# A change to a kernel

A Trainium2 kernel in raw Bass. Each change is traced through the code before it is run; then its result is given, and at the end why.

## The inputs

From the reference program:

~~~python
kernel_name = 'mk_macaron_d2_jaxref_r8_340bd6'
~~~

The reference program's inputs, by name, type and shape:

~~~text
L0_attn_x: float32 [2, 512, 256]
L0_attn_W_in: float32 [1024, 256]
L0_attn_conv_w: float32 [512, 4]
L0_attn_conv_b: float32 [512]
L0_attn_W_x: float32 [160, 512]
L0_attn_W_dt: float32 [512, 128]
L0_attn_b_dt: float32 [512]
L0_attn_A_log: float32 [512, 16]
L0_attn_Dp: float32 [512]
L0_attn_W_out: float32 [256, 512]
L0_ffn_W1: float32 [1024, 256]
L0_ffn_W2: float32 [256, 1024]
L0_ffn_W3: float32 [1024, 256]
L1_attn_Wq: float32 [256, 256]
L1_attn_bq: float32 [256]
L1_attn_Wk: float32 [256, 256]
L1_attn_bk: float32 [256]
L1_attn_Wv: float32 [256, 256]
L1_attn_bv: float32 [256]
L1_attn_Wo: float32 [256, 256]
L1_attn_bo: float32 [256]
L1_ffn_gate_w: float32 [8, 256]
L1_ffn_w1: float32 [8, 256, 176]
L1_ffn_w2: float32 [8, 176, 256]
L1_ffn_w3: float32 [8, 256, 176]
L1_ffn_sw1: float32 [256, 176]
L1_ffn_sw2: float32 [176, 256]
L1_ffn_sw3: float32 [256, 176]
~~~

## The kernel

This version passes the check below. Parts that the changes do not touch are left out, as marked.

~~~python
import concourse.bass as bass
from concourse import mybir
from contextlib import ExitStack
import numpy as np
F32 = mybir.dt.float32
BF16 = mybir.dt.bfloat16
F32R = mybir.dt.float32r
ALU = mybir.AluOpType
ACT = mybir.ActivationFunctionType
AX = mybir.AxisListType
P = 128
NB, T, D = 2, 512, 256
# ... lines 13 to 15 left out
DI, DS, DTR, DCONV = 512, 16, 128, 4
EC = DI // P
# ... lines 18 to 30 left out
TILE_AT = [0, 512, 1024, 512 + TILE_COLS[1]]
PT_COLS = sum(TILE_COLS)
# ... lines 33 to 36 left out
B_BANK, C_BANK = 0, 1
# ... lines 38 to 42 left out
HEAD = 4
# ... lines 44 to 48 left out
FFN0, MAMBA, FFN1, MOE0, ATTN, MOE1 = range(6)
# ... lines 50 to 59 left out
CB = {"ident": (0, 128), "mask_q": (128, 256), "mask_k": (256, 384), "pick": (384, 416),
      "expert": (416, 416 + RC * P), "zero": (416 + RC * P, 416 + RC * P + 512)}
CB_COLS = 416 + RC * P + 512
def build(nc, x, W_in, conv_w, conv_b, W_x, W_dt, b_dt, A_log, Dp, W_out, W1, W2, W3, Wq, bq, Wk, bk,
          Wv, bv, Wo, bo, gate_w, w1, w2, w3, sw1, sw2, sw3, const_f, const_b, aux_q, aux_k, out):
    ctx = ExitStack()
    with ctx:
# ... lines 67 to 69 left out
            return ctx.enter_context(nc.semaphore(name))
        x_tok = sb("x_tok", NB * TC * D)
        xn_tok = sb("xn_tok", TC * D)
        xnT = sb("xnT", 2 * NB * DC * T, F32R)
        xnT_hi, xnT_lo = xnT[:, 0:NB * DC * T], xnT[:, NB * DC * T:]
        cf, cb = sb("cf", CF_COLS), sb("cb", CB_COLS, BF16)
        cols = sb("cols", 128)
        stats = sb("stats", 64)
        gated = sb("gated", 2 * T)
        route = sb("route", 1024)
        gateT = sb("gateT", 2 * DC * NE, F32R)
        sigT = sb("sigT", T)
        combT = sb("combT", T, BF16)
        ones_row = sb("ones_row", P)
        bo_row = sb("bo_row", D)
        with nc.sbuf_tensor("shared", [P, SHARED], F32) as shared:
            pass
        with nc.sbuf_tensor("below_moe_raw", [P, MOE_RAW_AT], F32), \
                nc.sbuf_tensor("moe_raw", [P, MOE_RAW_WORDS], F32) as moe_raw:
            pass
        weights_r = sb("weights_r", WORK_AT, F32R)
        work_r = sb("work_r", SHARED - WORK_AT, F32R)
# ... lines 92 to 97 stand in the diff
        def cut(region, at, n, dt=F32):
            words = n // 2 if dt == BF16 else n
            v = region[:, at:at + words]
            return (v.bitcast(dt) if dt == BF16 else v), at + words
        def halves(at, n):
            t, off = (weights_r, 0) if at < WORK_AT else (work_r, WORK_AT)
            return (t[:, at - off:at - off + n], t[:, at - off + n:at - off + 2 * n]), at + 2 * n
        def const_of(t, table, name):
            return t[:, table[name][0]:table[name][1]]
        ident, hadamard, lower = (const_of(cf, CF, n) for n in ("ident", "hadamard", "lower"))
        ident_b, mask_q, mask_k, pick, expert_b, zero_b = (
            const_of(cb, CB, n) for n in ("ident", "mask_q", "mask_k", "pick", "expert", "zero"))
        c_convw = cols[:, 0:16]
        c_convb, c_bdt, c_D = cols[:, 16:20], cols[:, 20:24], cols[:, 24:28]
        c_bq, c_bk, c_bv = cols[:, 28:30], cols[:, 30:32], cols[:, 32:34]
        minus_one = cols[:, 48:49]
        c_A = cols[:, 64:128]
        W2T, a = halves(0, FM * D)
        W1T, a = halves(a, DC * FH)
        W3T, a = halves(a, DC * FH)
        WinT, a = halves(a, DC * 2 * DI)
        WxdT, a = cut(shared, a, EC * DTR)
# ... lines 120 to 133 left out
        assert a <= ATTN_W_AT
        assert all(MM * D + m * P >= 2 * FM * D for m in MOE_ORDER[:2])
        w2_lo, a = cut(work_r, RING * 2 * T, MM * D)
        moe_end = WORK_AT + a
        raw = {}
        a = WORK_AT
        for name, n in (("W1", 2048), ("W3", 2048), ("Win", 2048), ("Wx", 512), ("Wxb", 512), ("Wdt", 512),
                        ("Wout", 1024), ("Wq", 512), ("Wk", 512), ("Wv", 512), ("Wo", 512),
                        ("gate", 256), ("vec", 128)):
            raw[name], a = cut(shared, a, n)
        w2_raw, a = cut(shared, a, DC * FH)
        w2_mix, a = cut(shared, a, DC * FH)
        w2_raw2, a = cut(shared, a, DC * FH)
        xc, a = cut(shared, WORK_AT, EC * T)
        zs, a = cut(shared, a, EC * T)
        delta, a = cut(shared, a, EC * T)
        dx, a = cut(shared, a, EC * T)
        dbx, a = cut(shared, a, 4 * 2 * T)
        hst, a = cut(shared, a, 2 * 2 * T)
        hc, a = cut(shared, a, 4 * 2 * T)
        assert a <= SHARED
        dtT = dbx[:, 7 * T:8 * T]
# ... lines 156 to 161 stand in the diff
        q_stack, a = cut(shared, 0, NH * T, BF16)
        k_stack, a = cut(shared, a, NH * T, BF16)
        v_tok, a = cut(shared, a, TC * D)
        q32, a = cut(shared, a, DC * T)
        k32, a = cut(shared, a, DC * T)
        v32, a = cut(shared, a, DC * T)
        q_parts, a = cut(shared, a, 3 * DC * T, BF16)
        k_parts, a = cut(shared, a, 3 * DC * T, BF16)
        m_all, a = cut(shared, a, NH * TC)
        m_rest, a = cut(shared, a, NH * TC)
        m_parts, a = cut(shared, a, 3 * NH * TC, BF16)
        m_rows, a = cut(shared, a, HALVES * P, BF16)
        w2_end = 4 * DC * MH + MM * D
        o_four, a = cut(shared, max(a, w2_end), T)
        o_tok, a = cut(shared, a, TC * D)
        recip, a = cut(shared, a, 16)
        assert a <= ATTN_W_AT
        v_four, a = cut(shared, WORK_AT, TC * 4 * 32)
        pT, a = cut(shared, a, 2 * PT_COLS)
        assert a <= moe_end
        oT, a = cut(shared, moe_end, DC * T)
        assert a <= MOE_RAW_AT
        def part_of(parts, c, i):
            return parts[:, (c * 3 + i) * T:(c * 3 + i + 1) * T]
        ld = {n: sem("ld_" + n) for n in ("x0", "x1", "const", "W1", "W3", "W2", "Win", "Wx", "Wdt", "Wout", "attn",
                                          "cols", "gate", "vec", "moe", "bo", "aux")}
        prep_tr, prep_ev, prep_low = sem("prep_tr"), sem("prep_ev"), sem("prep_low")
        rest_tr, rest_ev, rest_low = sem("rest_tr"), sem("rest_ev"), sem("rest_low")
        w2_mixed, w2_up, w2_ev, had_up, had_ev = (sem(n) for n in ("w2_mixed", "w2_up", "w2_ev", "had_up", "had_ev"))
        had_hi, moe_hi, moe_split = sem("had_hi"), sem("moe_hi"), sem("moe_split")
        col_ready, a_ready = sem("col_ready"), sem("a_ready")
        var_ready, sd_ready = sem("var_ready"), sem("sd_ready")
        xn_done, xnT_tr = sem("xn_done"), sem("xnT_tr")
        xnT_high, xnT_ev = sem("xnT_high"), sem("xnT_ev")
        down_done, resid_done = sem("down_done"), sem("resid_done")
        dve_chain = sem("dve_chain")
        stored = sem("stored")
        def stage_sems(stage, names):
            return {n: sem(f"s{stage}_{n}") for n in names}
        S = {}
        for st in (FFN0, FFN1):
            S[st] = stage_sems(st, ("up", "silu", "prod", "high", "hid", "used"))
        for st in (MOE0, MOE1):
# ... lines 205 to 211 stand in the diff
        def tap_at(b, c, tap):
            return b * len(TAPS) + (TAPS.index((c, tap)) + 1)
        S[ATTN] = stage_sems(ATTN, ("qkv", "cast", "rest", "v_ev", "vt", "vtok", "wroteq0", "wroteq1", "wrotek0",
                                    "wrotek1", "stacked0", "stacked1", "stacked2", "stacked3", "s1", "max",
                                    "mparts", "mt", "mrows", "mwrote0", "mwrote1", "mstacked0", "mstacked1",
                                    "s2", "p", "v4", "av", "o4", "ot", "otok", "oT_up", "oT", "rc"))
        CAST = {n: i + 1 for i, n in enumerate(("k32", "k_hi", "q_hi", "k_mid", "q_mid", "k_lo", "q_lo"))}
        REST = {n: i + 1 for i, n in enumerate(("q32", "k_1", "q_1", "k_2", "q_2"))}
        def cast_at(b, c, name):
            return b * (DC * len(CAST)) + (c * len(CAST) + CAST[name])
        def rest_at(b, c, name):
# ... lines 223 to 229 stand in the diff
            for h in HEADED[name]:
                eng.sem_inc(h, HEAD)
        def over_batches(eng, body, peeled=False):
            if peeled:
                body(0)
                body(1)
            else:
                with eng.Fori(0, NB) as b:
                    body(b)
        def add_softplus(eng, c, link, wait_for_log):
            pos, low = sp_pos[c], sp_low[c]
            dt_, x_, o = (t[:, c * T:(c + 1) * T] for t in (delta, xc, dx))
            link(eng.tensor_tensor(low, low, dt_, ALU.subtract))
            link(eng.tensor_tensor(low, pos, low, ALU.subtract))
            wait_for_log()
            link(eng.tensor_tensor(dt_, low, o, ALU.add))
            return eng.tensor_tensor(o, dt_, x_, ALU.mult)
        class TensorProgram:
            def __init__(self, pe):
                self.pe = pe
            def prepare(self):
                pe = self.pe
# ... lines 252 to 261 left out
            def transpose_group(self, o, group):
                for at, width, src in group:
                    last = nc.tensor.transpose(o[0:src.shape[1], at:at + width], src, ident[0:width, 0:width])
# ... lines 265 to 301 left out
            def norm_transpose(self, k, ch, at=7):
                pe = self.pe
                pe.wait_ge(xn_done, k)
                if at == 7:
                    pe.wait_ge(xnT_ev, 2 * (k - 1) + ch)
                for tc in range(TC):
                    last = nc.tensor.transpose(bank(at)[:, tc * P:(tc + 1) * P],
                                               xn_tok[:, tc * D + ch * P:tc * D + (ch + 1) * P], ident[:, :])
                last.then_inc(xnT_tr, 1)
# ... lines 311 to 313 left out
            def input_product(self, o, w, at, rows, stride, b):
                for k in range(DC):
                    cols_ = slice(k * stride + at, k * stride + at + rows)
                    x_ = bass.ds(b * DC * T + k * T, T)
# ... lines 318 to 335 left out
            def down_chunk(self, s, b, count, p, rows, w2, at):
                self.pe.wait_ge(s["hid"], HEAD + b * count + p + 1)
                hi, lo = ring[p % RING]
                for tc in range(TC):
                    t = slice(tc * P, (tc + 1) * P)
                    last = self.product(bank(5 + tc // 2)[:, (tc % 2) * D:(tc % 2 + 1) * D],
                                        (hi[0:rows, t], lo[0:rows, t]),
                                        (w2[0][0:rows, at:at + D], w2[1][0:rows, at:at + D]),
                                        False, p == count - 1 and tc % 2 == 1)
                last.then_inc(s["used"] if p < count - 1 else down_done, 1)
            def ffn(self, st, b):
                pe, s, it = self.pe, S[st], 2 * st + b
                preparing = st == FFN0 and b == 0
                pe.wait_ge(xnT_ev, 2 * it + 2)
                for m in range(FM + 2):
# ... lines 351 to 358 left out
                    if m in (FM - 1, FM):
# ... lines 360 to 362 left out
                        self.norm_transpose(it + 2, m - (FM - 1), at=(7, 4)[m - (FM - 1)])
# ... lines 364 to 373 left out
            def moe(self, st, b):
                pe, s, it = self.pe, S[st], 2 * st + b
# ... lines 376 to 420 left out
            def mamba(self, b):
                pe, s, it = self.pe, S[MAMBA], 2 * MAMBA + b
# ... lines 423 to 425 left out
                pe.wait_ge(rest_ev, len(PREP_REST))
                pe.wait_ge(rest_low, REST_LOWS[-1])
                pe.wait_ge(xnT_ev, 2 * it + 2)
                for c in range(2 * EC):
                    if c == EC + 1:
                        pe.wait_ge(resid_done, HEAD + it)
                    if c == 2 * EC - 1:
                        for k in range(EC):
                            pe.wait_ge(s["xc"], b * EC + k + 1)
                            last = project(bank(0), WxdT, DTR, k)
                        last.then_inc(s["dt"], 1)
                    self.input_product(bank(c), WinT, c * P, P, 2 * DI, b).then_inc(s["xp"] if c < EC else s["z"], 1)
                pe.wait_ge(s["dtT"], b + 1)
                for c in SOFTPLUS_ORDER:
                    if 2 + c >= EC:
                        pe.wait_ge(s["zs"], b * EC + 2 + c - EC + 1)
                    nc.tensor.matmul(bank(2 + c), WdtT[:, c * P:(c + 1) * P], dtT, start=True, stop=True)\
                        .then_inc(s["dl"], 1)
                for k in range(EC):
                    last = project(bank(1), WxbT, 96, k)
                last.then_inc(s["bc"], 1)
                def broadcast_b(half, n):
# ... lines 448 to 457 stand in the diff
                        last = nc.tensor.matmul(bank(SUM_BANKS[j]), ident[:, :],
                                                hc[:, slot * 2 * T + j * T:slot * 2 * T + (j + 1) * T],
                                                start=False, stop=stop)
                    last.then_inc(s["ys"], 1)
                def open_sums():
                    for j in range(2):
                        nc.tensor.matmul(bank(SUM_BANKS[j]), ident_b[:, :], zero_b[:, :],
                                         start=True, stop=False)
                pe.wait_ge(s["stack"], b + 1)
                broadcast_b(0, 0)
                pe.wait_ge(s["abs"], (b + 1) * EC)
                open_sums()
                for half in range(2):
                    def quad(q, first=False, final=False):
                        for u in range(4):
                            n = q * 4 + u
                            if u < 3 or not final:
# ... lines 475 to 481 stand in the diff
                                add_state(0, DS - 4 + u, u, stop=(u == 3))
                    quad(0, first=True)
                    if half:
                        pe.wait_ge(s["yf"], b * 3 + 1)
                        open_sums()
                    with pe.Fori(1, DS // 4 - 1) as q:
                        quad(q)
                    quad(DS // 4 - 1, final=True)
                def output(c):
                    for tc in range(TC):
                        last = nc.tensor.matmul(bank(MAMBA_OUT[tc // 2])[:, (tc % 2) * D:(tc % 2 + 1) * D],
                                                zs[:, c * T + tc * P:c * T + (tc + 1) * P],
                                                WoutT[:, c * D:(c + 1) * D], start=False,
                                                stop=(c == EC - 1 and tc % 2 == 1))
                    return last
                pe.wait_ge(s["scan"], HEAD + (b + 1) * 2 * DS - 1)
                for j in range(2):
                    nc.tensor.matmul(bank(MAMBA_OUT[j]), ident_b[:, :], zero_b[:, :], start=True, stop=False)
                for u in range(4):
                    if u == 0:
                        output(0)
# ... lines 503 to 509 stand in the diff
                    pe.wait_ge(s["yf"], b * 3 + c)
                    last = output(c)
                last.then_inc(down_done, 1)
            def attention(self, b):
                pe, s, it = self.pe, S[ATTN], 2 * ATTN + b
                pe.wait_ge(xnT_ev, 2 * it + 2)
                for n, (w, c) in enumerate(((WqT, 0), (WkT, 0), (WqT, 1), (WkT, 1), (WvT, 0), (WvT, 1))):
                    if n == 5:
                        pe.wait_ge(resid_done, HEAD + it)
                    self.input_product(bank(n), w, c * P, P, D, b).then_inc(s["qkv"], 1)
                for c in range(DC):
                    pe.wait_ge(s["v_ev"], b * DC + c + 1)
                    for tc in range(TC):
                        last = nc.tensor.transpose(bank(6 - 2 * c)[:, tc * P:(tc + 1) * P],
                                                   v32[:, c * T + tc * P:c * T + (tc + 1) * P], ident[:, :])
                    last.then_inc(s["vt"], 1)
                def scores_by_query(first, end, quad, before):
                    with pe.Fori(first, end) as g:
                        for qc in range(TC):
                            n = (qc + 1) * P
                            pe.wait_ge(s["max"], HEAD + b * 32 + g * 4 + qc - 3)
                            if qc == 0:
# ... lines 532 to 534 left out
                            for j in range(2):
                                o = bank(2 * qc + j)
                                nc.tensor.matmul(o[:, 0:n], q_stack[0:MAX_ROW, bass.ds((g * 2 + j) * T + qc * P, P)],
                                                 k_stack[0:MAX_ROW, bass.ds((g * 2 + j) * T, n)],
# ... lines 539 to 556 left out
                def scores(hq, j, first=False):
# ... lines 558 to 563 left out
                    for kc in range(TC):
                        n = TILE_COLS[kc]
                        o = bank(3 * (j % 2), 3)[:, TILE_AT[kc]:TILE_AT[kc] + n]
                        keys = k_stack[0:STACK, bass.ds((hq * 4 + j) * T + kc * P, P)]
                        nc.tensor.matmul(o, keys, q_stack[0:STACK, bass.ds((hq * 4 + j) * T + kc * P, n)],
# ... lines 569 to 571 left out
                def values(hq, j):
                    pe.wait_ge(s["p"], HEAD + b * NH + hq * 4 + (j + 1))
                    if j == 0:
                        pe.wait_ge(s["v4"], b * 4 + hq + 1)
                        pe.wait_ge(s["o4"], HEAD + b * 4 + hq)
                    for kc in range(TC):
                        n = TILE_COLS[kc]
                        at = (j % 2) * PT_COLS + TILE_AT[kc]
                        last = nc.tensor.matmul(bank(6)[32 * j:32 * j + 32, kc * P:T],
                                                v_four[:, (kc * 4 + j) * 32:(kc * 4 + j + 1) * 32],
                                                pT[:, at:at + n], start=(kc == 0), stop=(kc == TC - 1))
                    last.then_inc(s["av"], 1)
                def outputs_to_tokens(hq):
                    pe.wait_ge(s["o4"], HEAD + b * 4 + hq + 1)
# ... lines 586 to 611 left out
                for ch in range(DC):
                    self.norm_transpose(it + 2, ch, at=2 + ch)
# ... lines 614 to 623 left out
        class ScalarProgram:
            def __init__(self, act):
                self.act = act
            def prepare(self):
# ... lines 628 to 630 left out
                for n, (_, _, dst) in enumerate(PREP_FIRST):
                    act.wait_ge(prep_tr, n + 1)
                    o, src = evacuation(bank(n % 4), dst)
                    nc.scalar.activation(o, src, ACT.Copy).then_inc(prep_ev, 1)
                self.norm_evacuate(1, 0)
            def prepare_w2(self):
                act = self.act
                for g in range(FM // 2):
                    act.wait_ge(w2_up, g + 1)
                    nc.scalar.activation(w2_raw2[:, g * 512:(g + 1) * 512], side_bank(g), ACT.Copy)\
                        .then_inc(w2_ev, 1)
                for g in range(FM // 2):
                    act.wait_ge(had_up, g + 1)
                    nc.scalar.activation(W2T[0][:, g * 512:(g + 1) * 512], side_bank(g), ACT.Copy).then_inc(had_hi, 1)
            def prepare_rest(self, m, i):
                for n in rest_groups(m, i):
                    self.act.wait_ge(rest_tr, n + 1)
                    o, src = evacuation(side_bank(n), PREP_REST[n][2])
                    nc.scalar.activation(o, src, ACT.Copy).then_inc(rest_ev, 1)
            def prepare_decay(self):
# ... lines 651 to 654 left out
                nc.scalar.mul(c_A, c_A, -1.0).then_inc(a_ready, 1)
            def norm_evacuate(self, k, target, chunks=range(DC), banks=(7, 7)):
                for ch in chunks:
                    self.act.wait_ge(xnT_tr, 2 * (k - 1) + ch + 1)
                    nc.scalar.activation(xnT_hi[:, bass.ds(target * DC * T + ch * T, T)], bank(banks[ch]), ACT.Copy)\
# ... lines 660 to 670 left out
            def high(self, s, b, count, p, rows=P):
# ... lines 672 to 674 left out
                nc.scalar.activation(ring[p % RING][0][0:rows, :], gated[0:rows, slot * T:(slot + 1) * T], ACT.Copy)\
                    .then_inc(s["high"], 1)
            def ffn(self, st, b):
                act, s, it = self.act, S[st], 2 * st + b
# ... lines 679 to 700 left out
            def moe(self, st, b):
                act, s, it = self.act, S[st], 2 * st + b
# ... lines 703 to 711 left out
                for p in range(2, MM + 1):
                    if p == 3:
                        act.wait_ge(s["combt"], b + 1)
                        nc.scalar.activation(combT[0:3 * NE, :], bank(7)[0:3 * NE, :].bitcast(BF16)[:, 0:T],
                                             ACT.Copy).then_inc(s["combT"], 1)
# ... lines 717 to 724 left out
            def mamba(self, b):
                act, s, it = self.act, S[MAMBA], 2 * MAMBA + b
# ... lines 727 to 738 left out
                        nc.scalar.activation(chunk(xc, c - 2), chunk(xc, c - 2), ACT.Silu).then_inc(s["xc"], 1)
                for c in range(EC):
                    if c == EC - 1:
                        act.wait_ge(s["dt"], b + 1)
                        nc.scalar.activation(dtT, bank(0), ACT.Copy).then_inc(s["dtT"], 1)
                    act.wait_ge(s["z"], b * EC + c + 1)
                    nc.scalar.activation(chunk(zs, c), bank(EC + c), ACT.Silu).then_inc(s["zs"], 1)
                nc.scalar.preload_act_table_set("natural_log_exp_and_others")
                def softplus_parts(c):
                    act.wait_ge(s["dl"], b * EC + SOFTPLUS_RANK[c] + 1)
                    if c not in SOFTPLUS_DVE:
                        nc.scalar.activation(sp_pos[c], bank(2 + c), ACT.Relu, bias=c_bdt[:, c:c + 1])
                    nc.scalar.activation(chunk(delta, c), bank(2 + c), ACT.Abs, bias=c_bdt[:, c:c + 1])\
                        .then_inc(s["abs"], 1)
                    act.wait_ge(s["abs"], b * EC + SOFTPLUS_RANK[c] + 1)
                    nc.scalar.activation(chunk(delta, c), chunk(delta, c), ACT.Exp, scale=-1.0).then_inc(s["e"], 1)
                    act.wait_ge(s["e"], b * EC + SOFTPLUS_RANK[c] + 1)
                    nc.scalar.activation(chunk(dx, c), chunk(delta, c), ACT.Ln, bias=1.0).then_inc(s["ln"], 1)
                    if c not in SOFTPLUS_DVE:
                        low = sp_low[c]
                        nc.scalar.activation(low, chunk(delta, c), ACT.Identity, bias=1.0).then_inc(s["u"], 1)
                        act.wait_ge(s["u"], b * 4 + (2 * SOFTPLUS_POOL.index(c) + 1))
# ... lines 761 to 766 stand in the diff
                    at = (b * 2 + half) * DS + n
                    act.wait_ge(s["scan"], HEAD + at - 1)
                    for j in range(2):
                        c = 2 * half + j
                        last = nc.scalar.activation(decay[u % 2][:, j * T + 1:(j + 1) * T],
# ... lines 772 to 781 stand in the diff
                        step(half, u, u)
                    with act.Fori(1, DS // 4) as q:
                        for u in range(4):
                            step(half, q * 4 + u, u)
                self.norm_sd(it + 2)
                self.norm_evacuate(it + 2, 1 - b, banks=(0, 1))
            def attention(self, b):
                act, s, it = self.act, S[ATTN], 2 * ATTN + b
                def chunk(t, c):
                    return t[:, c * T:(c + 1) * T]
                def cast(c, name, dst, src, needs):
                    act.wait_ge(s["rest"], rest_at(b, c, needs))
                    nc.scalar.activation(dst, src, ACT.Copy).then_inc(s["cast"], 1)
                def keys(c):
                    act.wait_ge(s["qkv"], b * 6 + 2 * c + 2)
                    nc.scalar.activation(chunk(k32, c), bank(2 * c + 1), ACT.Identity, bias=c_bk[:, c:c + 1])\
                        .then_inc(s["cast"], 1)
                def split(c):
                    k, q = chunk(k32, c), chunk(q32, c)
                    act.wait_ge(s["cast"], cast_at(b, c, "k32"))
                    nc.scalar.activation(part_of(k_parts, c, 0), k, ACT.Copy).then_inc(s["cast"], 1)
                    cast(c, "q_hi", part_of(q_parts, c, 0), q, "q32")
                    cast(c, "k_mid", part_of(k_parts, c, 1), k, "k_1")
# ... lines 805 to 815 left out
                for c in range(DC):
                    act.wait_ge(s["vt"], b * DC + c + 1)
                    nc.scalar.activation(v_tok.rearrange("p (t d) -> p t d", t=TC)[:, :, c * P:(c + 1) * P],
                                         bank(6 - 2 * c).rearrange("p (t d) -> p t d", t=TC), ACT.Copy)\
# ... lines 820 to 822 left out
                for half in range(HALVES):
                    act.wait_ge(s["mt"], b * HALVES + half + 1)
                    nc.scalar.activation(m_rows[0:3 * HH * TC, half * P:(half + 1) * P],
                                         bank(MAX_BANKS[half]).bitcast(BF16)[0:3 * HH * TC, 0:P], ACT.Copy)\
# ... lines 827 to 832 left out
                def group(hq, final=False):
# ... lines 834 to 839 left out
                    nc.scalar.activation(o_four, bank(6), ACT.Copy).then_inc(s["o4"], 1)
# ... lines 841 to 845 left out
                for c in range(DC):
                    act.wait_ge(s["oT_up"], b * DC + c + 1)
                    nc.scalar.activation(oT[:, c * T:(c + 1) * T], bank(c), ACT.Copy).then_inc(s["oT"], 1)
        class VectorProgram:
# ... lines 850 to 858 left out
            def stage(self, body, links, peeled=False):
# ... lines 860 to 864 left out
                self.base += NB * links
# ... lines 866 to 901 left out
            def norm(self, b, k, free=None):
                dve = self.dve
                rows = [x_tok[:, bass.ds((b * TC + tc) * D, D)] for tc in range(TC)]
# ... lines 905 to 916 left out
                dve.wait_ge(xnT_tr, 2 * (k - 1))
# ... lines 918 to 924 left out
            def norm_low(self, k, target, chunks=range(DC), banks=(7, 7)):
                for ch in chunks:
                    self.dve.wait_ge(xnT_high, 2 * (k - 1) + ch + 1)
                    x_ = bass.ds(target * DC * T + ch * T, T)
                    nc.vector.tensor_tensor(xnT_lo[:, x_], bank(banks[ch]), xnT_hi[:, x_], ALU.subtract)\
                        .then_inc(xnT_ev, 1)
            def residual(self, it, b, scale, banks=(5, 6)):
                dve = self.dve
                dve.wait_ge(down_done, it + 1)
                for h in range(2):
                    r = x_tok[:, bass.ds((b * TC + 2 * h) * D, 2 * D)]
# ... lines 936 to 949 left out
            def ffn(self, st, b):
                s, it = S[st], 2 * st + b
# ... lines 952 to 972 left out
            def moe(self, st, b):
                dve, s, it = self.dve, S[st], 2 * st + b
# ... lines 975 to 993 left out
            def route_weights(self, s, b):
# ... lines 995 to 1004 left out
                other = s3.unsqueeze(2).broadcast_to([P, TC, NE, NE])
                own = s3.unsqueeze(3).broadcast_to([P, TC, NE, NE])
# ... lines 1007 to 1012 left out
                self.link(v.tensor_tensor(eq, eq, lower.unsqueeze(1).broadcast_to([P, TC, NE * NE]), ALU.mult))
# ... lines 1014 to 1021 left out
                self.link(v.tensor_tensor(w3d, w3d, total.unsqueeze(2).broadcast_to([P, TC, NE]), ALU.mult))
# ... lines 1023 to 1030 left out
            def mamba(self, b):
                dve, v, s, it = self.dve, nc.vector, S[MAMBA], 2 * MAMBA + b
# ... lines 1033 to 1042 left out
                def softplus(c):
# ... lines 1044 to 1049 left out
                    add_softplus(v, c, self.link, lambda: dve.wait_ge(s["ln"], b * EC + SOFTPLUS_RANK[c] + 1))\
                        .then_inc(s["dx"], 1)
                softplus(0)
                dve.wait_ge(s["bc"], b + 1)
                ps = bank(1)[0:96, :]
                self.link(v.tensor_copy(bc_hi[0:96, :], ps))
                v.tensor_copy(bc_stack[0:32, :], bc_hi[0:32, :])
                self.link(v.tensor_tensor(bc_rest[0:96, :], ps, bc_hi[0:96, :], ALU.subtract))
                self.link(v.tensor_copy(bc_mid[0:96, :], bc_rest[0:96, :]))
                v.tensor_copy(bc_stack[32:64, :], bc_mid[32:64, :])
                self.link(v.tensor_tensor(bc_rest[0:96, :], bc_rest[0:96, :], bc_mid[0:96, :], ALU.subtract))
                v.tensor_copy(bc_stack[64:96, :], bc_rest[64:96, :]).then_inc(s["stack"], 1)
                softplus(1)
                dve.wait_ge(s["dx"], (b + 1) * 2)
                def times_b(half, n, u):
                    at = (b * 2 + half) * DS + n
                    dve.wait_ge(s["B"], at + 1)
                    dve.wait_ge(s["scan"], HEAD + at - 3)
                    v.tensor_tensor(dbx[:, u * 2 * T:(u + 1) * 2 * T].rearrange("p (c t) -> p c t", c=2),
                                    dx[:, 2 * half * T:2 * (half + 1) * T].rearrange("p (c t) -> p c t", c=2),
                                    bank(B_BANK).unsqueeze(1).broadcast_to([P, 2, T]), ALU.mult)\
                        .then_inc(s["mul"], 1)
                def scan(half, n, u):
                    at = (b * 2 + half) * DS + n
                    dve.wait_ge(s["dA"], at + 1)
                    dve.wait_ge(s["mul"], HEAD + at + 1)
                    dve.wait_ge(s["hc"], HEAD + at - 1)
                    v.tensor_tensor_scan(hst[:, (u % 2) * 2 * T:(u % 2 + 1) * 2 * T], decay[u % 2],
                                         dbx[:, u * 2 * T:(u + 1) * 2 * T], 0.0, ALU.mult, ALU.add)\
                        .then_inc(s["scan"], 1)
                def states(half, q, final=False):
                    for u in range(4):
                        if u < 3 or not final:
                            times_b(half, q * 4 + u + 1, (u + 1) % 4)
                        elif half == 0:
                            dve.wait_ge(s["dx_p"], (b + 1) * 2)
                            times_b(1, 0, 0)
                        scan(half, q * 4 + u, u)
                def finish(half):
                    dve.wait_ge(s["ys"], HEAD + (b * 2 + half + 1) * DS)
                    for j in range(2):
                        c = slice((2 * half + j) * T, (2 * half + j + 1) * T)
                        self.link(v.scalar_tensor_tensor(xc[:, c], xc[:, c], c_D[:, 2 * half + j:2 * half + j + 1],
                                                         bank(SUM_BANKS[j]), ALU.mult, ALU.add))
                        ins = v.tensor_tensor(zs[:, c], xc[:, c], zs[:, c], ALU.mult)
                        if half or j:
# ... lines 1096 to 1101 stand in the diff
                times_b(0, 0, 0)
                with dve.Fori(0, quads - 1) as q:
                    states(0, q)
                states(0, quads - 1, final=True)
                states(1, 0)
                finish(0)
                with dve.Fori(1, quads - 1) as q:
                    states(1, q)
                states(1, quads - 1, final=True)
                self.norm(1 - b, it + 2, (s["hc"], HEAD + (b + 1) * 2 * DS))
                finish(1)
                self.norm_low(it + 2, 1 - b, banks=(0, 1))
                self.residual(it, b, 1.0, MAMBA_OUT)
            def attention(self, b):
                dve, v, s, it = self.dve, nc.vector, S[ATTN], 2 * ATTN + b
                v4 = v_four.rearrange("p (k j e) -> p k j e", k=TC, j=4)
                def rest(c, x, parts, part, needs):
                    dve.wait_ge(s["cast"], cast_at(b, c, needs))
                    x = x[:, c * T:(c + 1) * T]
                    v.tensor_tensor(x, x, part_of(parts, c, part), ALU.subtract).then_inc(s["rest"], 1)
                def queries(c):
                    dve.wait_ge(s["qkv"], b * 6 + 2 * c + 1)
# ... lines 1124 to 1136 left out
                def maxima(first, end):
                    with dve.Fori(first, end) as g:
                        for qc in range(TC):
                            n = (qc + 1) * P
                            dve.wait_ge(s["s1"], b * 32 + g * 4 + qc + 1)
                            v.reduce_max(m_all.rearrange("p (h c) -> p h c", c=TC)[:, bass.ds(g * 2, 2), qc],
# ... lines 1143 to 1155 left out
                def load_values(hq):
                    dve.wait_ge(s["vtok"], b * DC + DC)
                    dve.wait_ge(s["av"], HEAD + b * NH + hq * 4)
                    v.tensor_copy(v4[:, :, :, 0:HD],
                                  v_tok.rearrange("p (k f) -> p k f", k=TC)[:, :, bass.ds(hq * 4 * HD, 4 * HD)]
                                  .rearrange("p k (j e) -> p k j e", j=4)).then_inc(s["v4"], 1)
                def divide(hq):
# ... lines 1163 to 1166 left out
                    v.tensor_tensor(o_tok.rearrange("p (t f) -> p t f", t=TC)[:, :, bass.ds(hq * 4 * HD, 4 * HD)]
# ... lines 1168 to 1170 left out
                                    .broadcast_to([P, TC, 4, HD]), ALU.mult).then_inc(s["otok"], 1)
# ... lines 1172 to 1205 left out
        def evacuation(src, dst):
            _, d, kind, _ = dst
            if kind == "three":
                src = src[:, 0:EC * 32].rearrange("p (k c) -> p k c", k=EC).unsqueeze(2).broadcast_to([P, EC, 3, 32])
            elif kind:
                src = src[:, 0:kind]
# ... lines 1212 to 1219 left out
            n = (m - 2) * 3 + i
            return (n,) if 2 <= m < FM and n < len(PREP_REST) else ()
        block = ctx.enter_context(nc.Block())
        @block.sync
        def _(sp):
            def rows_of(w, n=P):
                return w.rearrange("(r p) c -> p r c", p=n)
            def grid(t, r):
                return t.rearrange("p (r c) -> p r c", r=r)
            def load_x(b):
                sp.dma_start(x_tok[:, b * TC * D:(b + 1) * TC * D].rearrange("p (n d) -> p n d", d=D),
                             x[b].rearrange("(t p) d -> p t d", p=P)).then_inc(ld[f"x{b}"], 16)
            load_x(0)
            sp.dma_start(cf[:, :], const_f).then_inc(ld["const"], 16)
            sp.dma_start(grid(raw["W1"], FM), rows_of(W1)).then_inc(ld["W1"], 16)
            sp.dma_start(grid(raw["W3"], FM), rows_of(W3)).then_inc(ld["W3"], 16)
            sp.dma_start(grid(w2_raw, DC), rows_of(W2)).then_inc(ld["W2"], 16)
            load_x(1)
            sp.dma_start(grid(raw["Win"], FM), rows_of(W_in)).then_inc(ld["Win"], 16)
            sp.dma_start(raw["Wx"], W_x[0:DTR, :]).then_inc(ld["Wx"], 16)
            sp.dma_start(raw["Wxb"][0:32, :], W_x[DTR:DTR + 2 * DS, :]).then_inc(ld["Wx"], 16)
            sp.dma_start(grid(raw["Wdt"], EC), rows_of(W_dt)).then_inc(ld["Wdt"], 16)
# ... lines 1242 to 1247 stand in the diff
                    v = dst[:, k * MH:(k + 1) * MH]
                    sp.dma_start(v[:, 0:NE * EH].rearrange("p (e h) -> p e h", e=NE),
                                 w[:, k * P:(k + 1) * P, :].rearrange("e p h -> p e h")).then_inc(ld["moe"], 16)
                sp.dma_start(dst[:, :].rearrange("p (k h) -> p k h", k=DC)[:, :, NE * EH:MH],
                             sw.rearrange("(k p) h -> p k h", p=P)).then_inc(ld["moe"], 16)
            sp.dma_start(w2s[:, 0:RC * D].rearrange("p (m d) -> p m d", m=RC),
                         w2.rearrange("e h d -> (e h) d").rearrange("(m p) d -> p m d", p=P)).then_inc(ld["moe"], 16)
            sp.dma_start(w2s[:, RC * D:(RC + 1) * D], sw2[0:P, :]).then_inc(ld["moe"], 16)
            sp.dma_start(w2s[0:LAST_ROWS, (RC + 1) * D:MM * D], sw2[P:EH, :]).then_inc(ld["moe"], 16)
            sp.wait_ge(down_done, 2 * MOE0 + 2)
            sp.dma_start(k_stack[POS_ROW:STACK, :], aux_k).then_inc(ld["aux"], 16)
            sp.dma_start(q_stack[POS_ROW:MAX_ROW, :], aux_q).then_inc(ld["aux"], 16)
            def attention_moves(b):
                s = S[ATTN]
                sources = (("k", k_parts, scratch_k, k_stack), ("q", q_parts, scratch_q, q_stack))
                for c in range(DC):
                    for quad in (2 * c, 2 * c + 1):
                        sp.wait_ge(s[f"stacked{quad}"], b * 16 * 6)
                    for i, part in enumerate(("hi", "mid", "lo")):
                        for n, parts, scratch, _ in sources:
                            sp.wait_ge(s["cast"], cast_at(b, c, f"{n}_{part}"))
                            sp.dma_start(scratch[c, i].rearrange("d h t -> h d t"), part_of(parts, c, i))\
                                .then_inc(s[f"wrote{n}{c}"], 16)
                    for quad in range(2):
                        heads = slice((2 * c + quad) * 4 * T, (2 * c + quad + 1) * 4 * T)
                        own = slice(quad * 4, (quad + 1) * 4)
                        for n, _, scratch, stack in sources:
                            sp.wait_ge(s[f"wrote{n}{c}"], (b + 1) * 16 * 3)
                            sp.wait_ge(s["s2"], b * NH)
                            sp.wait_ge(down_done, 2 * ATTN + b)
                            row = 0
                            for part, slots in Q_RUNS:
                                if n == "k":
                                    src = scratch[c, 0:slots, :, own].rearrange("i d h t -> (i d) (h t)")
                                else:
                                    src = scratch[c, part:part + 1, :, own].rearrange("i d h t -> i d (h t)")\
                                        .broadcast_to([slots, HD, 4 * T])
                                sp.dma_start(stack[row:row + slots * HD, heads], src)\
# ... lines 1286 to 1294 left out
                        .then_inc(s[f"mstacked{half}"], 16)
            over_batches(sp, attention_moves, peeled=True)
            for b in range(NB):
                sp.wait_ge(resid_done, HEAD + 2 * MOE1 + b + 1)
                sp.dma_start(out[b].rearrange("(t p) d -> p t d", p=P),
                             x_tok[:, b * TC * D:(b + 1) * TC * D].rearrange("p (t d) -> p t d", d=D))\
                    .then_inc(stored, 16)
            sp.wait_ge(stored, 32)
        @block.gpsimd
        def _(pool):
            def mamba(b):
                s = S[MAMBA]
                for i, c in enumerate(SOFTPLUS_POOL):
                    links = [(b * 2 + i) * 3]
                    def link(ins):
                        links[0] += 1
                        ins.then_inc(s["sp"], 1)
                        pool.wait_ge(s["sp"], links[0])
                    pool.wait_ge(s["u"], b * 4 + (2 * i + 2))
                    add_softplus(nc.gpsimd, c, link, lambda: pool.wait_ge(s["ln"], b * EC + SOFTPLUS_RANK[c] + 1))\
                        .then_inc(s["dx_p"], 1)
                with pool.Fori(0, 2 * DS // 4) as q:
# ... lines 1317 to 1323 stand in the diff
                            hst[:, (u % 2) * 2 * T:(u % 2 + 1) * 2 * T].rearrange("p (c t) -> p c t", c=2),
                            c_bc[:, (u % 2) * T:(u % 2 + 1) * T].unsqueeze(1).broadcast_to([P, 2, T]),
                            ALU.mult).then_inc(s["hc"], 1)
            zero = cols[:, 49:50]
            halved = [0]
            def halve(pieces):
                for src, hi, lo in pieces:
                    z = zero[0:src.shape[0]]
                    z = (z.unsqueeze(1) if len(src.shape) == 3 else z).broadcast_to(list(src.shape))
                    last = nc.gpsimd.tensor_tensor(hi, src, z, ALU.add)
                last.then_inc(moe_hi, 1)
                halved[0] += 1
                pool.wait_ge(moe_hi, halved[0])
                for src, hi, lo in pieces:
                    last = nc.gpsimd.tensor_tensor(lo, src, hi, ALU.subtract)
                return last
            def rows_of_chunk(m):
                return LAST_ROWS if m == MM - 1 else P
            def halve_up(p):
                m = MOE_ORDER[p]
                def part(t):
                    return t.rearrange("p (k h) -> p k h", k=DC)[:, :, m * P:m * P + rows_of_chunk(m)]
# ... lines 1346 to 1355 left out
            start_heads(pool, "POOL")
# ... lines 1357 to 1359 left out
            pool.wait_ge(S[FFN1]["up"], NB * FM)
# ... lines 1361 to 1364 left out
            s = S[ATTN]
            pool.wait_ge(s["s2"], NB * NH)
            pool.wait_ge(s["av"], HEAD + NB * NH)
            pool.wait_ge(s["v4"], NB * 4)
# ... lines 1369 to 1372 left out
        def _(act):
# ... lines 1374 to 1376 left out
            at = 0
            for v in (conv_b, b_dt, Dp, bq, bk, bv):
                n = v.shape[0] // P
                act.dma_start(raw["vec"][at:at + n, :], v.rearrange("(c p) -> c p", p=P)).then_inc(ld["vec"], 16)
                at += n
# ... lines 1382 to 1457 left out
    for sp in slope:
# ... lines 1459 to 1465 left out
def kernel(**inputs):
# ... lines 1467 to 1470 left out
    for name in _INS:
        a = np.ascontiguousarray(inputs[name])
        arrays[f"in_{name}_dram"] = a
        args.append(nc.dram_tensor(f"in_{name}_dram", a.shape, mybir.dt.from_np(a.dtype), kind="ExternalInput").ap())
    for name, a in _constants().items():
        arrays[name] = a
        ap = nc.dram_tensor(name, a.shape, mybir.dt.from_np(a.dtype), kind="ExternalInput").ap()
        args.append(ap if a.dtype == np.float32 else ap.bitcast(BF16))
    out = nc.dram_tensor("out_dram", (NB, T, D), F32, kind="ExternalOutput").ap()
# ... lines 1480 to 1482 left out
~~~

## The check

Each version is built for the chip and then run in the instruction-level simulator with its race detector on. The run must end, and the outputs must be finite and agree with the reference within bounds. A version can fail by a data race, a semaphore race, a deadlock, NaN or inf, wrong values, a read of memory that it has not written, or a refusal by the build. The simulator fills memory that was never written with NaN and refuses most reads of bytes that still belong to an earlier tile.

## Change 1, to the kernel above

~~~diff
--- before.py
+++ after.py
@@ -92,6 +92,7 @@
         PS = ctx.enter_context(nc.psum_tensor("PS", [P, 8 * 512], F32))
         scratch_q = nc.dram_tensor("scratch_q", (DC, 3, HD, HH, T), BF16, kind="Internal").ap()
         scratch_k = nc.dram_tensor("scratch_k", (DC, 3, HD, HH, T), BF16, kind="Internal").ap()
+        scratch_c = nc.dram_tensor("scratch_c", (NB, DS, T), F32, kind="Internal").ap()
         scratch_m = nc.dram_tensor("scratch_m", (HALVES, 3 * HH * TC, P), BF16, kind="Internal").ap()
         def bank(i, n=1):
             return PS[:, i * 512:(i + n) * 512]
@@ -156,6 +157,7 @@
         sp_pos = [hc[:, c * T:(c + 1) * T] for c in range(EC)]
         sp_low = [hc[:, (EC + c) * T:(EC + c + 1) * T] for c in range(EC)]
         c_bc, bc_stack = xn_tok, combT
+        c_rows = dbx[0:2 * DS, 4 * T:5 * T]
         bc_rest = hst[:, 0:T]
         bc_hi, bc_mid = hst[:, T:3 * T // 2].bitcast(BF16), hst[:, 3 * T // 2:2 * T].bitcast(BF16)
         decay = [bank(at, 2) for at in PAIR_BANK]
@@ -205,7 +207,7 @@
             S[st] = stage_sems(st, ("up", "silu", "prod", "high", "hid", "used", "score", "sig", "sigt",
                                     "comb", "combt", "combT", "cb", "mixed"))
         S[MAMBA] = stage_sems(MAMBA, ("xp", "z", "ini", "tap", "xc", "zs", "dt", "dtT", "bc", "stack", "dl", "abs",
-                                      "e", "ln", "u", "sp", "dx", "dx_p", "col0", "B", "C", "cev", "dA", "mul",
+                                      "e", "ln", "u", "sp", "dx", "dx_p", "col0", "B", "crows", "cst", "cld", "dA", "mul",
                                       "scan", "hc", "ys", "yf"))
         TAPS = sorted(((c, DCONV - 2 - i) for c in range(EC) for i in range(DCONV - 1)),
                       key=lambda ct: (2 * ct[0] + (DCONV - 2 - ct[1]) * 1.5, ct[0]))
@@ -223,7 +225,7 @@
             return b * (DC * len(REST)) + (c * len(REST) + REST[name])
         HEADED = {"DVE": [resid_done, S[MAMBA]["mul"], S[MAMBA]["scan"], S[ATTN]["max"], S[ATTN]["otok"]]
                   + [S[st][n] for st in (FFN0, FFN1, MOE0, MOE1) for n in ("hid", "prod")],
-                  "ACT": [S[MAMBA]["cev"], S[ATTN]["p"], S[ATTN]["o4"]], "POOL": [S[MAMBA]["hc"]],
+                  "ACT": [S[ATTN]["p"], S[ATTN]["o4"]], "POOL": [S[MAMBA]["hc"]],
                   "PE": [S[MAMBA]["ys"], S[ATTN]["av"], S[ATTN]["ot"]]
                   + [S[st]["used"] for st in (FFN0, FFN1, MOE0, MOE1)]}
         def start_heads(eng, name):
@@ -448,10 +450,6 @@
                     pe.wait_ge(s["mul"], HEAD + (b * 2 + half) * DS + n)
                     nc.tensor.matmul(bank(B_BANK), pick[0:96, bass.ds(n, 1)].broadcast_to([96, P]),
                                      bc_stack[0:96, :], start=True, stop=True).then_inc(s["B"], 1)
-                def broadcast_c(half, n):
-                    pe.wait_ge(s["cev"], HEAD + (b * 2 + half) * DS + n)
-                    nc.tensor.matmul(bank(C_BANK), pick[0:96, bass.ds(n + DS, 1)].broadcast_to([96, P]),
-                                     bc_stack[0:96, :], start=True, stop=True).then_inc(s["C"], 1)
                 def add_state(half, n, slot, stop=False):
                     pe.wait_ge(s["hc"], HEAD + (b * 2 + half) * DS + n + 1)
                     for j in range(2):
@@ -475,7 +473,6 @@
                                 broadcast_b(half, n + 1)
                             elif half == 0:
                                 broadcast_b(1, 0)
-                            broadcast_c(half, n)
                             if not first:
                                 add_state(half, n - 4, u)
                             elif half:
@@ -503,7 +500,6 @@
                     add_state(1, DS - 4 + u, u, stop=(u == 3))
                 output(1)
                 pe.wait_ge(s["mul"], HEAD + (b + 1) * 2 * DS)
-                pe.wait_ge(s["cev"], HEAD + (b + 1) * 2 * DS)
                 for ch in range(DC):
                     self.norm_transpose(it + 2, ch, at=ch)
                 for c in (2, 3):
@@ -761,6 +757,8 @@
                         nc.scalar.activation(low, low, ACT.Identity, bias=minus_one).then_inc(s["u"], 1)
                 for c in SOFTPLUS_ORDER:
                     softplus_parts(c)
+                act.wait_ge(s["bc"], b + 1)
+                nc.scalar.activation(c_rows, bank(1)[0:2 * DS, :], ACT.Copy).then_inc(s["crows"], 1)
                 act.wait_ge(s["col0"], b + 1)
                 act.wait_ge(a_ready, 2)
                 def step(half, n, u):
@@ -772,10 +770,6 @@
                                                     delta[:, c * T + 1:(c + 1) * T], ACT.Exp,
                                                     scale=c_A[:, bass.ds(n + c * DS, 1)])
                     last.then_inc(s["dA"], 1)
-                    act.wait_ge(s["C"], at + 1)
-                    act.wait_ge(s["hc"], HEAD + at - 1)
-                    nc.scalar.activation(c_bc[:, (u % 2) * T:(u % 2 + 1) * T], bank(C_BANK), ACT.Copy)\
-                        .then_inc(s["cev"], 1)
                 for half in range(2):
                     act.wait_ge(s[("dx", "dx_p")[half]], (b + 1) * 2)
                     for u in range(4):
@@ -1096,6 +1090,7 @@
                             ins.then_inc(s["yf"], 1)
                 quads = DS // 4
                 dve.wait_ge(s["zs"], (b + 1) * EC)
+                dve.wait_ge(s["cst"], (b + 1) * 16)
                 for t in decay:
                     last = v.memset(t.rearrange("p (c t) -> p c t", t=T)[:, :, 0:1], 0.0)
                 last.then_inc(s["col0"], 1)
@@ -1242,6 +1237,21 @@
             sp.dma_start(grid(raw["Wout"], DC), rows_of(W_out)).then_inc(ld["Wout"], 16)
             for name, w in (("Wq", Wq), ("Wk", Wk), ("Wv", Wv), ("Wo", Wo)):
                 sp.dma_start(grid(raw[name], DC), rows_of(w)).then_inc(ld["attn"], 16)
+            def state_rows(b):
+                s = S[MAMBA]
+                sp.wait_ge(s["crows"], b + 1)
+                sp.dma_start(scratch_c[b], c_rows[DS:2 * DS, :]).then_inc(s["cst"], 16)
+                sp.wait_ge(s["cst"], (b + 1) * 16)
+                for half in range(2):
+                    for n in range(DS):
+                        at = (b * 2 + half) * DS + n
+                        sp.wait_ge(s["hc"], HEAD + at - 1)
+                        sp.dma_start(c_bc[:, (n % 2) * T:(n % 2 + 1) * T],
+                                     scratch_c[b, n:n + 1, :].broadcast_to([P, T])).then_inc(s["cld"], 16)
+            for b in range(NB):
+                if b:
+                    sp.wait_ge(xnT_tr, 2 * (2 * MAMBA + 2))
+                state_rows(b)
             sp.wait_ge(down_done, 2 * MAMBA + 2)
             for dst, w, sw in ((w1s, w1, sw1), (w3s, w3, sw3)):
                 for k in range(DC):
@@ -1317,7 +1327,7 @@
                     for u in range(4):
                         at = b * 2 * DS + q * 4 + u
                         pool.wait_ge(s["scan"], HEAD + at + 1)
-                        pool.wait_ge(s["cev"], HEAD + at + 1)
+                        pool.wait_ge(s["cld"], at * 16 + 16)
                         pool.wait_ge(s["ys"], HEAD + at - 3)
                         nc.gpsimd.tensor_tensor(
                             hc[:, u * 2 * T:(u + 1) * 2 * T].rearrange("p (c t) -> p c t", c=2),
~~~

### Trace

1. Inventory, in diff order.
   - Adds DRAM `scratch_c` (NB, 16, 512) in F32.
   - Adds `c_rows = dbx[0:32, 4T:5T]`, a view of `dbx` product slot 2.
   - Drops semaphores `C` and `cev`; adds `crows`, `cst` and `cld`. The ACT head list loses `cev`.
   - PE loses `broadcast_c` (bank 1), its call, and the `cev` wait before `norm_transpose`.
   - ACT gains a copy of `bank(1)[0:32]` to `c_rows`, and loses the C evacuation with its `C` and `hc` waits.
   - DVE gains a wait for `cst` before the `decay` memsets.
   - SP gains `state_rows`: one store, then 32 row loads per batch into `c_bc` (`xn_tok`).
   - Pool waits for `cld >= at*16+16` in place of `cev`.

2. Shapes and values. `W_x[DTR:DTR+2*DS]` has 32 rows, B then C. The removed selector used `pick[..., n + DS]`, so C row n is row 16+n. `c_rows[DS:2*DS]` is 16 by 512 and matches `scratch_c[b]`. Each load broadcasts `[1, 512]` to `[128, 512]`, matching one half of the used part of `c_bc` (`xn_tok` is 4*256 = 1024 columns, two slots of 512). All operands are F32. The ACT input starts at partition 0, and the DMAs touch only SBUF and DRAM. Reading the fp32 row in place of the three-part sum keeps the value.

3. Does another buffer overlap `c_rows`? `dtT` is 7T:8T, and `times_b(0,0,0)` writes 0:2T. Slot 2 (4T:6T) is first written by `times_b` for n=2. Before that DVE passes `wait_ge(s["cst"], (b+1)*16)`, and the store has then read the row. In batch 0 `cst` reaches 16, in batch 1 it reaches 32, and SP waits for the first before going on. For the batch 1 overwrite, PE reaches the second batch only after the last states have been summed, and ACT follows its `bc`. Ordered.

4. Does the DRAM row exist before it is loaded? SP waits for `cst >= (b+1)*16` between store and loads. The Trainium skill's page on DMA (DMA: Bandwidth & Descriptors) requires exactly such a full completion wait between a DMA write and a dependent DMA read. Batch 1 uses another DRAM row set. That side closes.

5. Is `xn_tok` free? Batch 0 loads start after `crows` is 1, which follows PE `bc`. The PE transposes for k=2 and k=3 are issued during FFN0, before that. In the middle, Mamba batch 0 normalizes k=4 only after `hc >= HEAD+32`, so Pool has read every C row, and its `cld` waits cover the loads. Batch 1 waits for `xnT_tr >= 2*(2*1+2) = 8`. Transpose k=4 brings it from 2*3=6 to 8, and those transposes are the readers. Closed.

6. Is a `c_bc` slot reused too soon? With HEAD=4, load at=0 waits for `hc >= 3`, load 1 for 4, load 2 for 5, load 17 for 20, load 63 for 66. Count 5 means product 0 is done, so slot 0 is free for load 2. Count 66 means products 0..61 are done, so slot 1 is free for load 63. Reuse is covered.

7. Removed waits. ACT no longer waits for `hc`. Its decay writes still wait for `scan >= HEAD+at-1`, so scan at-2 has released that decay pair. Before batch 1 ACT passes `norm_evacuate`, whose `xnT_tr` count follows all of PE's sums, so `sp_pos` in `hc` is free. PE's `norm_transpose` at bank 1 formerly needed `cev`; the remaining bank 1 readers precede the scans, through `stack` for DVE and through ACT's first `dA` for ACT. No cycle appears: SP needs `hc` of at-2, and Pool needs load at.

8. Do ACT and DVE meet in bank 1? Both wait only for `bc >= b+1`. ACT then reads `bank(1)[0:32]`; DVE reads `ps = bank(1)[0:96]` in `tensor_copy`, and again in `tensor_tensor` for `bc_rest`. ACT comes there after four `softplus_parts`, DVE after `softplus(0)`, which waits for only one `ln` rank. No printed line orders the two engines' reads. The Trainium skill's PSUM page counts ScalarE read with VectorE read on one bank and quadrant as a collision. This is a possible overlap, dependent on timing; the check may or may not count read against read.

9. Can `cld` name the load that Pool needs? Trip at=0: SP issues load 0 (`hc >= 3`) and at once load 1 (`hc >= 4`), since the head already gives 4. Both carry `.then_inc(s["cld"], 16)`, and SP has no wait for `cld` between them. Pool waits for `cld >= 16` before reading slot 0.
   - Load 0 may have added 12 while load 1 has added 4, and the wait passes with part of slot 0 unwritten. Whole completion in the other order also meets it.
   - The same DMA page states that two DMAs in flight on one semaphore can satisfy the earlier count before the earlier data has landed, and that completion is not FIFO per issuing engine.
   - Trip at=17: load 17 needs `hc >= 20`, so product 15 is done, while load 16 can still be in flight because Pool has not yet passed its `cld >= 272`. Again both are outstanding.
   - Last trip at=63: load 63 needs product 61, and load 62 can be in flight while Pool waits for 62*16+16 = 1008. Same ambiguity.

10. Could other lines close step 9? `scan` orders DVE and Pool, and `ys` orders PE and Pool; neither orders two DMAs. The `hc` gate does not bound outstanding loads to one. The older multi-DMA semaphores whose waits are printed, such as `wrote` at `(b+1)*16*3`, are waited on for a group total, unlike this intermediate count. It stays open on the first load pair already.

11. Weighing: layout, reuse and liveness hold. The bank 1 reads in step 8 come earlier in program time but depend on overlap, and no bytes are changed. The `cld` wait can be met by different increments on every pair of loads within a batch, from at=0, a structural property independent of simulated timing. The forecast is a semaphore race on `cld`, with the bank 1 meeting as second candidate.

Verdict before the run: it fails with a semaphore race (chance of passing: 12 in 100).

### Result

The version failed with a data race.

~~~text
PsumBankConflict: PSUM bank conflict (core 0): Activation READ(PS) and the earlier DVE READ(PS) both use PSUM bank 1, partitions 0-31, and nothing orders them: the earlier instruction is DVE instruction #140 and engine Activation is only synchronized with DVE instructions through #131.
Prior Instruction I-2312 : DVE TensorTensor out=[dt.float32@shared_set+34304:[[40448, 96], [1, 512]]] in=[dt.float32@PS_set+512:[[4096, 96], [1, 512]], dt.bfloat16@shared_set+69632:[[80896, 96], [1, 512]]] op=AluOpType.subtract  update:S[dve_chain]++1
Current Instruction I-1011 : ACT Activation wait:S[s1_bc]>=R[Activation_tmp_971] out=[dt.float32@shared_set+32256:[[40448, 32], [1, 512]]] in=[dt.float32@PS_set+512:[[4096, 32], [1, 512]], 0, 1, 0] func=ActivationFunctionType.Copy  update:S[s1_crows]++1
~~~

## Trying a fix

Step 8 found this: ACT I-1011, the `c_rows` copy, and DVE #140 (I-2312), the `bc_rest` subtract, both read bank 1, partitions 0-31, while ACT knows DVE only through #131. `stack` follows both DVE reads. Step 9's unordered `cld` increments are mended too.

~~~diff
--- before.py
+++ after.py
@@ -758,5 +758,5 @@
                 for c in SOFTPLUS_ORDER:
                     softplus_parts(c)
-                act.wait_ge(s["bc"], b + 1)
+                act.wait_ge(s["stack"], b + 1)
                 nc.scalar.activation(c_rows, bank(1)[0:2 * DS, :], ACT.Copy).then_inc(s["crows"], 1)
                 act.wait_ge(s["col0"], b + 1)
@@ -1249,4 +1249,5 @@
                         sp.dma_start(c_bc[:, (n % 2) * T:(n % 2 + 1) * T],
                                      scratch_c[b, n:n + 1, :].broadcast_to([P, T])).then_inc(s["cld"], 16)
+                        sp.wait_ge(s["cld"], at * 16 + 16)
             for b in range(NB):
                 if b:
~~~

DVE raises `stack` after both linked reads of bank 1, and itself waits for `bc`, so the ACT copy follows them. Each row load now follows the full count of its predecessor, so no later increment can fill Pool's count. No cycle appears: all `softplus_parts` precede the new ACT wait, and a load completes without Pool. Reuse in steps 3, 5 and 6 stays covered; left-out lines remain a small risk. Chance of passing: 85 in 100.

The patched version passed the check.

The passing run confirms that the patched version satisfies the check; it was not run on a chip. The `stack` wait cures the bank 1 conflict. The `cld` hunk closes step 9's race but adds more order than needed: SP never has two row loads in flight, although `c_bc` has two slots. One count per slot, in the `stage_sems` names, `state_rows` and Pool's wait, would keep that overlap. No run tested this hunk alone.

## Why change 1 failed

The rule comes from the Trainium skill's PSUM page: two engines on one bank and quadrant collide, ScalarE read with VectorE read included. Before the change ACT's bank 1 read followed `C`, whose matmul PE issued after `wait_ge(s["stack"], b + 1)`. That page says such overlap raises an error and mostly returns wrong data, so on a chip the kernel could give wrong results if the reads coincide.

The trace in hindsight. Step 8 had the real pair and the right rule, then left it hedged: "the check may or may not count read against read". Step 11 ranked it down because the reads "depend on overlap, and no bytes are changed". The check reports a pair that nothing orders, so overlap in time did not have to be shown. The copy also stands ahead of every C-row load in program order; that order was printed.

Step 9 is sound: load 1's increment is ordered neither after Pool's wait nor after load 0's increments. No run reported it, because the bank conflict came first and the patched version mends both.

To carry over. When a change adds one engine's access to a PSUM bank and 32-partition quadrant that another engine also accesses, look for waits that order the two accesses themselves; read against read counts, and a wait that both readers share on the PE producer does not order them. Rank the fault that program order meets first.
